# Retiming of the Pool engine's side work in the scan weave, and a split of the Tensor engine's start-up wait on prepared weights

A Trainium2 kernel in raw Bass, reviewed for correctness before it was run.

## The reference

~~~python
import numpy as np
import jax
import jax.numpy as jnp
def _softmax(x, axis=-1):
    return jax.nn.softmax(x, axis=axis)
def _gelu(x):
    return jax.nn.gelu(x, approximate=True)
def _silu(x):
    return jax.nn.silu(x)
def _sigmoid(x):
    return jax.nn.sigmoid(x)
def _layernorm(x, axis=-1, eps=1e-05):
    m = jnp.mean(x, axis=axis, keepdims=True)
    v = jnp.var(x, axis=axis, keepdims=True)
    return (x - m) / jnp.sqrt(v + eps)
def _scatter_add(tgt, idx, src, axis=0):
    return tgt.at[idx].add(src)
def _segment_sum(src, seg, n):
    return jax.ops.segment_sum(src, seg, n)
kernel_name = 'mk_decoder_postln_d1_seqx_r2_31b922'
def setup_inputs(seed: int=0):
    np.random.seed(seed)
    _w = jnp.asarray
    def _rec_inputs():
        import jax
        import jax.numpy as jnp
        _rk = jax.random.key(seed)
        x = -0.0003929 + 0.9999 * jax.random.normal(jax.random.fold_in(_rk, 1), (16, 224, 512), jnp.float32)
        _lenS = 224 - jax.random.randint(jax.random.fold_in(_rk, 7), (16,), 0, max(1, 224 // 4) + 1, jnp.int32)
        _lenS2 = 750 - jax.random.randint(jax.random.fold_in(_rk, 8), (16,), 0, max(1, 750 // 4) + 1, jnp.int32)
        _ctx_2048P = jax.random.normal(jax.random.fold_in(_rk, 11), (16, 16, 1024), jnp.float32)
        _ctx_2048c = jax.random.dirichlet(jax.random.fold_in(_rk, 511), 0.3 * jnp.ones((16,), jnp.float32), (16, 750))
        _ctx_2048t = jnp.einsum('bsk,bkd->bsd', _ctx_2048c, _ctx_2048P)
        _ctx_2048t = _ctx_2048t * jax.lax.rsqrt(jnp.mean(jnp.square(_ctx_2048t)) + 1e-12) * 0.953939
        ctx_2048 = 4.13588e-05 + 0.999923 * (_ctx_2048t + 0.3 * jax.random.normal(jax.random.fold_in(_rk, 611), (16, 750, 1024), jnp.float32))
        _validS = jnp.arange(224)[None, :] < _lenS[:, None]
        _validS2 = jnp.arange(750)[None, :] < _lenS2[:, None]
        _causal = jnp.tril(jnp.ones((224, 224), dtype=bool))
        mask_BxS2_if0 = jnp.where(jnp.ones((16, 750), dtype=bool), 4, 0).astype(jnp.int32)
        return (x, ctx_2048, mask_BxS2_if0)
    x, ctx_2048, mask_BxS2_if0 = _rec_inputs()
    def _L0_attn_setup():
        import jax, jax.numpy as jnp
        import numpy as np
        from jax import lax
        D_MODEL = 512
        D_STATE = 16
        D_CONV = 4
        EXPAND = 2
        D_INNER = EXPAND * D_MODEL
        DT_RANK = (D_MODEL + 15) // 16
        B, L = (2, 1024)
        EPS = 1e-05
        def _selective_scan(deltaA, deltaBu, Cm):
            def step(h, inp):
                dA, dBu, c = inp
                h = dA * h + dBu
                y = jnp.einsum('bdn,bn->bd', h, c)
                return (h, y)
            h0 = jnp.zeros(deltaA.shape[0:1] + deltaA.shape[2:], deltaA.dtype)
            _, ys = lax.scan(step, h0, (deltaA.transpose(1, 0, 2, 3), deltaBu.transpose(1, 0, 2, 3), Cm.transpose(1, 0, 2)))
            return ys.transpose(1, 0, 2)
        key = jax.random.key(seed)
        ks = jax.random.split(key, 12)
        s = 0.02
        x = jax.random.normal(ks[0], (B, L, D_MODEL), dtype=jnp.float32)
        norm_w = jnp.ones((D_MODEL,), dtype=jnp.float32)
        in_proj_w = jax.random.normal(ks[1], (2 * D_INNER, D_MODEL), dtype=jnp.float32) * s
        conv_w = jax.random.normal(ks[2], (D_INNER, D_CONV), dtype=jnp.float32) * 0.1
        conv_b = jax.random.normal(ks[3], (D_INNER,), dtype=jnp.float32) * 0.01
        x_proj_w = jax.random.normal(ks[4], (DT_RANK + 2 * D_STATE, D_INNER), dtype=jnp.float32) * s
        dt_proj_w = jax.random.normal(ks[5], (D_INNER, DT_RANK), dtype=jnp.float32) * 0.1
        dt_proj_b = jax.random.normal(ks[6], (D_INNER,), dtype=jnp.float32) * 0.5 - 4.0
        A_log = jnp.log(jnp.broadcast_to(jnp.arange(1, D_STATE + 1, dtype=jnp.float32), (D_INNER, D_STATE)))
        Dp = jnp.ones((D_INNER,), dtype=jnp.float32)
        out_proj_w = jax.random.normal(ks[7], (D_MODEL, D_INNER), dtype=jnp.float32) * s
        return {'x': x, 'norm_w': norm_w, 'in_proj_w': in_proj_w, 'conv_w': conv_w, 'conv_b': conv_b, 'x_proj_w': x_proj_w, 'dt_proj_w': dt_proj_w, 'dt_proj_b': dt_proj_b, 'A_log': A_log, 'Dp': Dp, 'out_proj_w': out_proj_w}
    _L0_attn_all = _L0_attn_setup()
    _L0_attn_in = {k: v for k, v in _L0_attn_all.items() if k in ('norm_w', 'in_proj_w', 'conv_w', 'conv_b', 'x_proj_w', 'dt_proj_w', 'dt_proj_b', 'A_log', 'Dp', 'out_proj_w')}
    del _L0_attn_all
    def _L0_xattn_setup():
        import jax, jax.numpy as jnp
        import numpy as np
        B, L, P = (4, 2048, 512)
        D_MODEL = 512
        D_GLOBAL = 1024
        HEADDIM = 32
        EPSILON = 0.001
        RMS_EPS = 1e-05
        def rmsnorm(x, g, eps=RMS_EPS):
            var = jnp.mean(jnp.square(x), axis=-1, keepdims=True)
            return x * jax.lax.rsqrt(var + eps) * g
        def _hnet_depool(h, h_patch_full, patch_lens):
            h_patch = h_patch_full[..., :D_MODEL]
            bsz, plen = (h_patch.shape[0], h_patch.shape[1])
            seqlen = h.shape[1]
            logp = jnp.full((bsz, plen), -EPSILON, dtype=jnp.float32)
            bidx = jnp.cumsum(patch_lens, axis=1) - 1
            boundary_mask = jnp.zeros((bsz, seqlen), dtype=jnp.int32)
            boundary_mask = boundary_mask.at[jnp.arange(bsz)[:, None], bidx].set(1)
            dt = (-jnp.log(-jnp.expm1(logp))).astype(h_patch.dtype)
            x = h_patch / dt[..., None]
            n_heads = D_MODEL // HEADDIM
            A = -jnp.ones((n_heads,), dtype=jnp.float32)
            bcoef = jnp.exp(logp).astype(h_patch.dtype)
            x4 = x.reshape(bsz, plen, n_heads, HEADDIM)
            a = jnp.exp(dt[:, :, None] * A[None, None, :])
            u = (dt * bcoef)[:, :, None, None] * x4
            a_b = jnp.broadcast_to(a[..., None], u.shape)
            def comb(lft, rgt):
                aL, uL = lft
                aR, uR = rgt
                return (aL * aR, uL * aR + uR)
            _, s = jax.lax.associative_scan(comb, (a_b, u), axis=1)
            depool = s.reshape(bsz, plen, D_MODEL)
            plug = jnp.clip(jnp.cumsum(boundary_mask, axis=1) - 1, 0, plen - 1)
            depool_out = depool[jnp.arange(bsz)[:, None], plug]
            return depool_out + h
        key = jax.random.key(seed)
        k1, k2, k3, k4 = jax.random.split(key, 4)
        embeds = jax.random.normal(k1, (B, L, D_MODEL), dtype=jnp.float32)
        patch_embeds = jax.random.normal(k2, (B, P, D_GLOBAL), dtype=jnp.float32)
        patch_lens = jnp.full((B, P), L // P, dtype=jnp.int64)
        W_in = jax.random.normal(k3, (D_MODEL, D_MODEL), dtype=jnp.float32) * 0.02
        b_in = jnp.zeros((D_MODEL,), dtype=jnp.float32)
        g_res = jnp.ones((D_MODEL,), dtype=jnp.float32)
        g_init = jnp.ones((D_GLOBAL,), dtype=jnp.float32)
        return {'embeds': embeds, 'patch_embeds': patch_embeds, 'patch_lens': patch_lens, 'W_in': W_in, 'b_in': b_in, 'g_res': g_res, 'g_init': g_init}
    _L0_xattn_all = _L0_xattn_setup()
    _L0_xattn_in = {k: v for k, v in _L0_xattn_all.items() if k in ('W_in', 'b_in', 'g_res', 'g_init')}
    del _L0_xattn_all
    def _L0_ffn_setup():
        import math
        import jax, jax.numpy as jnp
        import numpy as np
        B, S, D, F, E = (8, 1024, 512, 2048, 8)
        CAPACITY_FACTOR = 1.0
        key = jax.random.key(seed)
        k1, k2, k3, k4 = jax.random.split(key, 4)
        x = jax.random.normal(k1, (B, S, D), dtype=jnp.float32)
        Wr = jax.random.normal(k2, (D, E), dtype=jnp.float32) * (1.0 / math.sqrt(D))
        W1 = jax.random.normal(k3, (E, D, F), dtype=jnp.float32) * (1.0 / math.sqrt(D))
        W2 = jax.random.normal(k4, (E, F, D), dtype=jnp.float32) * (1.0 / math.sqrt(F))
        return {'x': x, 'Wr': Wr, 'W1': W1, 'W2': W2}
    _L0_ffn_all = _L0_ffn_setup()
    _L0_ffn_in = {k: v for k, v in _L0_ffn_all.items() if k in ('Wr', 'W1', 'W2')}
    del _L0_ffn_all
    return {'x': x, 'ctx_2048': ctx_2048, 'mask_BxS2_if0': mask_BxS2_if0, 'L0_attn_norm_w': _L0_attn_in['norm_w'], 'L0_attn_in_proj_w': _L0_attn_in['in_proj_w'], 'L0_attn_conv_w': _L0_attn_in['conv_w'], 'L0_attn_conv_b': _L0_attn_in['conv_b'], 'L0_attn_x_proj_w': _L0_attn_in['x_proj_w'], 'L0_attn_dt_proj_w': _L0_attn_in['dt_proj_w'], 'L0_attn_dt_proj_b': _L0_attn_in['dt_proj_b'], 'L0_attn_A_log': _L0_attn_in['A_log'], 'L0_attn_Dp': _L0_attn_in['Dp'], 'L0_attn_out_proj_w': _L0_attn_in['out_proj_w'], 'L0_xattn_W_in': _L0_xattn_in['W_in'], 'L0_xattn_b_in': _L0_xattn_in['b_in'], 'L0_xattn_g_res': _L0_xattn_in['g_res'], 'L0_xattn_g_init': _L0_xattn_in['g_init'], 'L0_ffn_Wr': _L0_ffn_in['Wr'], 'L0_ffn_W1': _L0_ffn_in['W1'], 'L0_ffn_W2': _L0_ffn_in['W2']}
def reference(x, ctx_2048, mask_BxS2_if0, L0_attn_norm_w, L0_attn_in_proj_w, L0_attn_conv_w, L0_attn_conv_b, L0_attn_x_proj_w, L0_attn_dt_proj_w, L0_attn_dt_proj_b, L0_attn_A_log, L0_attn_Dp, L0_attn_out_proj_w, L0_xattn_W_in, L0_xattn_b_in, L0_xattn_g_res, L0_xattn_g_init, L0_ffn_Wr, L0_ffn_W1, L0_ffn_W2):
    import jax
    import jax.numpy as jnp
    def _L0_attn_ref(x, norm_w, in_proj_w, conv_w, conv_b, x_proj_w, dt_proj_w, dt_proj_b, A_log, Dp, out_proj_w):
        import jax, jax.numpy as jnp
        import numpy as np
        from jax import lax
        D_MODEL = 512
        D_STATE = 16
        D_CONV = 4
        EXPAND = 2
        D_INNER = EXPAND * D_MODEL
        DT_RANK = (D_MODEL + 15) // 16
        B, L = (2, 1024)
        EPS = 1e-05
        def _selective_scan(deltaA, deltaBu, Cm):
            def step(h, inp):
                dA, dBu, c = inp
                h = dA * h + dBu
                y = jnp.einsum('bdn,bn->bd', h, c)
                return (h, y)
            h0 = jnp.zeros(deltaA.shape[0:1] + deltaA.shape[2:], deltaA.dtype)
            _, ys = lax.scan(step, h0, (deltaA.transpose(1, 0, 2, 3), deltaBu.transpose(1, 0, 2, 3), Cm.transpose(1, 0, 2)))
            return ys.transpose(1, 0, 2)
        d_inner, d_conv = conv_w.shape
        d_state = A_log.shape[1]
        dt_rank = dt_proj_w.shape[1]
        rms = jnp.sqrt(jnp.mean(x * x, axis=-1, keepdims=True) + EPS)
        xn = norm_w * (x / rms)
        xz = jnp.einsum('bld,ed->ble', xn, in_proj_w)
        xi, z = jnp.split(xz, 2, axis=-1)
        xc = lax.conv_general_dilated(xi.transpose(0, 2, 1), conv_w[:, None, :], (1,), [(d_conv - 1, 0)], dimension_numbers=('NCL', 'OIL', 'NCL'), feature_group_count=d_inner)
        xc = jax.nn.silu(xc.transpose(0, 2, 1) + conv_b)
        dbl = jnp.einsum('bld,ed->ble', xc, x_proj_w)
        dt, Bm, Cm = jnp.split(dbl, [dt_rank, dt_rank + d_state], axis=-1)
        delta = jax.nn.softplus(jnp.einsum('blr,dr->bld', dt, dt_proj_w) + dt_proj_b)
        A = -jnp.exp(A_log)
        deltaA = jnp.exp(delta[..., None] * A)
        deltaBu = delta[..., None] * Bm[:, :, None, :] * xc[..., None]
        y = _selective_scan(deltaA, deltaBu, Cm)
        y = y + xc * Dp
        y = y * jax.nn.silu(z)
        out = jnp.einsum('bld,ed->ble', y, out_proj_w)
        return x + out
    def _L0_xattn_ref(embeds, patch_embeds, patch_lens, W_in, b_in, g_res, g_init):
        import jax, jax.numpy as jnp
        import numpy as np
        B, L, P = (4, 2048, 512)
        D_MODEL = 512
        D_GLOBAL = 1024
        HEADDIM = 32
        EPSILON = 0.001
        RMS_EPS = 1e-05
        def rmsnorm(x, g, eps=RMS_EPS):
            var = jnp.mean(jnp.square(x), axis=-1, keepdims=True)
            return x * jax.lax.rsqrt(var + eps) * g
        def _hnet_depool(h, h_patch_full, patch_lens):
            h_patch = h_patch_full[..., :D_MODEL]
            bsz, plen = (h_patch.shape[0], h_patch.shape[1])
            seqlen = h.shape[1]
            logp = jnp.full((bsz, plen), -EPSILON, dtype=jnp.float32)
            bidx = jnp.cumsum(patch_lens, axis=1) - 1
            boundary_mask = jnp.zeros((bsz, seqlen), dtype=jnp.int32)
            boundary_mask = boundary_mask.at[jnp.arange(bsz)[:, None], bidx].set(1)
            dt = (-jnp.log(-jnp.expm1(logp))).astype(h_patch.dtype)
            x = h_patch / dt[..., None]
            n_heads = D_MODEL // HEADDIM
            A = -jnp.ones((n_heads,), dtype=jnp.float32)
            bcoef = jnp.exp(logp).astype(h_patch.dtype)
            x4 = x.reshape(bsz, plen, n_heads, HEADDIM)
            a = jnp.exp(dt[:, :, None] * A[None, None, :])
            u = (dt * bcoef)[:, :, None, None] * x4
            a_b = jnp.broadcast_to(a[..., None], u.shape)
            def comb(lft, rgt):
                aL, uL = lft
                aR, uR = rgt
                return (aL * aR, uL * aR + uR)
            _, s = jax.lax.associative_scan(comb, (a_b, u), axis=1)
            depool = s.reshape(bsz, plen, D_MODEL)
            plug = jnp.clip(jnp.cumsum(boundary_mask, axis=1) - 1, 0, plen - 1)
            depool_out = depool[jnp.arange(bsz)[:, None], plug]
            return depool_out + h
        h = rmsnorm(embeds, g_res)
        h = jnp.einsum('bld,ed->ble', h, W_in) + b_in
        h_patch = rmsnorm(patch_embeds, g_init)
        return _hnet_depool(h, h_patch, patch_lens)
    def _L0_ffn_ref(x, Wr, W1, W2):
        import math
        import jax, jax.numpy as jnp
        import numpy as np
        B, S, D, F, E = (8, 1024, 512, 2048, 8)
        CAPACITY_FACTOR = 1.0
        b, s, d = x.shape
        t = b * s
        cap = max(math.ceil(t * CAPACITY_FACTOR / E), 1)
        xf = x.reshape(t, d)
        probs = jax.nn.softmax(xf.astype(jnp.float32) @ Wr, axis=-1)
        eidx = jnp.argmax(probs, axis=-1)
        p_tok = jnp.take_along_axis(probs, eidx[:, None], axis=1)[:, 0]
        onehot = jax.nn.one_hot(eidx, E, dtype=jnp.int32)
        rank_all = jnp.cumsum(onehot, axis=0) - onehot
        rank = jnp.take_along_axis(rank_all, eidx[:, None], axis=1)[:, 0]
        keep = rank < cap
        slot = jnp.where(keep, rank, cap)
        dispatch = jnp.zeros((E, cap + 1), dtype=jnp.int32).at[eidx, slot].set(jnp.arange(t, dtype=jnp.int32))
        valid = jnp.zeros((E, cap + 1), dtype=bool).at[eidx, slot].set(keep)
        dispatch = dispatch[:, :cap]
        valid = valid[:, :cap]
        xe = xf[dispatch]
        h = jnp.maximum(jnp.einsum('ecd,edf->ecf', xe, W1), 0.0)
        ye = jnp.einsum('ecf,efd->ecd', h, W2)
        pe = p_tok[dispatch]
        ye = ye * (pe * valid.astype(ye.dtype))[:, :, None]
        y = jnp.zeros((t, d), dtype=x.dtype).at[dispatch.reshape(-1)].add(ye.reshape(E * cap, d).astype(x.dtype))
        return y.reshape(b, s, d)
    x = _layernorm(x + _L0_attn_ref(x, L0_attn_norm_w, L0_attn_in_proj_w, L0_attn_conv_w, L0_attn_conv_b, L0_attn_x_proj_w, L0_attn_dt_proj_w, L0_attn_dt_proj_b, L0_attn_A_log, L0_attn_Dp, L0_attn_out_proj_w), axis=-1)
    x = _layernorm(x + _L0_xattn_ref(x, ctx_2048, mask_BxS2_if0, L0_xattn_W_in, L0_xattn_b_in, L0_xattn_g_res, L0_xattn_g_init), axis=-1)
    x = _layernorm(x + _L0_ffn_ref(x, L0_ffn_Wr, L0_ffn_W1, L0_ffn_W2), axis=-1)
    return x
_drawn_inputs = setup_inputs
def setup_inputs(seed=0):
    import zlib
    import numpy as np
    out = dict(_drawn_inputs(seed))
    spreads = {'L0_attn_norm_w': (1.0, 0.6),
     'L0_attn_Dp': (1.0, 0.6),
     'L0_xattn_b_in': (0.0, 0.1),
     'L0_xattn_g_res': (1.0, 0.2),
     'L0_xattn_g_init': (1.0, 0.2)}
    factors = {'L0_attn_in_proj_w': 4.102,
     'L0_attn_conv_w': 4.141,
     'L0_attn_conv_b': 8.0,
     'L0_attn_x_proj_w': 8.0,
     'L0_attn_dt_proj_w': 8.0,
     'L0_attn_dt_proj_b': 8.0,
     'L0_attn_A_log': 8.0,
     'L0_attn_out_proj_w': 4.49}
    for name, (base, spread) in spreads.items():
        noise = np.random.default_rng([zlib.crc32(name.encode()), seed]).standard_normal(out[name].shape)
        drawn = base * np.exp(spread * noise) if base else spread * noise
        out[name] = jnp.asarray(drawn.astype(out[name].dtype))
    for name, factor in factors.items():
        out[name] = (out[name] * factor).astype(out[name].dtype)
    return out
~~~

## The kernel before

This version passed the check below.

Parts that the change does not touch are left out, as marked.

~~~python
def build_decoder(nc, t):
    from contextlib import ExitStack
    import concourse.bass as bass
    from concourse import mybir
    fp32, i32 = mybir.dt.float32, mybir.dt.int32
    ALU, ACT, AX = mybir.AluOpType, mybir.ActivationFunctionType, mybir.AxisListType.X
    NB, L, D = t["x"].shape
    P = 128
    H = L // 2
    DC = D // P
    DI = t["w_out"].shape[0]
    KB = DI // P
    PAIRS = KB // 2
    NS = t["a_log"].shape[1] // KB
    R = t["w_dt"].shape[0]
    DCTX = t["ctx"].shape[2]
    PL = t["patch_lens"].shape[1]
    E, _, F = t["w1"].shape
    CAP = NB * L // E
    CM = CAP // H
    FK = F // P
    ROW = D + 4
    QN = 4
    Q = NS // QN
    SLOTS = KB * Q
    SUB = QN * L
    BIG_STEP = 1e28
    NO_SLOT = 1e6
    DEPOOL_EPS = 0.001
    import math
    DEPOOL_DT = -math.log(-math.expm1(-DEPOOL_EPS))
    LAST = NB - 1
    EXP_SET, LN_SET, SILU_SET = "natural_log_exp_and_others", "natural_log", "silu_and_others"
    ctx = ExitStack()
    with ctx:
        def sb(name, shape, dt=fp32):
            return ctx.enter_context(nc.sbuf_tensor(name, shape, dt))
        def sem(name):
            return ctx.enter_context(nc.semaphore(name))
        def dram(name, shape, dt=fp32):
            return nc.dram_tensor(name, shape, dt, kind="Internal").ap()
# ... lines 42 to 45 left out
        for name, n in (
            ("bc", 2 * NS * L), ("u", 4 * SUB), ("delta", KB * L), ("dx", KB * L), ("xc", 2 * KB * L),
            ("xT", DC * L), ("xn", DC * L), ("tp", 4 * 2 * L), ("w_in", DC * 2 * DI), ("gate", 2 * KB * L),
            ("w_out", KB * D), ("w_x", KB * 2 * R), ("w_xa", DC * D), ("diag", KB * P),
            ("x_res", 2 * D), ("r", 2 * D), ("hx", 2 * D), ("hT", 2 * DC * H), ("ctx", 2 * DCTX),
        ):
# ... lines 52 to 58 left out
        u_flat = flat("u").rearrange("p (k m) -> p k m", k=4)
        delta = flat("delta").rearrange("p (k l) -> p k l", k=KB)
        dx = flat("dx").rearrange("p (k l) -> p k l", k=KB)
        xc = flat("xc").rearrange("p (w k l) -> p w k l", w=2, k=KB)
        gate = flat("gate").rearrange("p (w k l) -> p w k l", w=2, k=KB)
        xT = flat("xT").rearrange("p (c l) -> p c l", c=DC)
        xn = flat("xn").rearrange("p (c l) -> p c l", c=DC)
        tp = flat("tp").rearrange("p (i k l) -> p i k l", i=4, k=2)
        w_in = flat("w_in").rearrange("p (c e) -> p c e", c=DC)
        w_out = flat("w_out").rearrange("p (k d) -> p k d", k=KB)
        w_x = flat("w_x").rearrange("p (k r) -> p k r", k=KB)
        w_xa = flat("w_xa").rearrange("p (c d) -> p c d", c=DC)
        diag = flat("diag").rearrange("p (k m) -> p k m", k=KB)
        x_res = flat("x_res").rearrange("p (h d) -> p h d", h=2)
        r = flat("r").rearrange("p (h d) -> p h d", h=2)
# ... lines 74 to 76 left out
        HB = NB // 2
        bidx_bc = [arena[0:H, plan[n][0]:plan[n][0] + HB * PL].rearrange("p (b j) -> p b j", b=HB)
                   for n in ("bc", "x_res")]
        assert HB * PL <= plan["bc"][1] and plan["x_res"][0] + HB * PL <= size[0]
        bidx_eq = [arena[0:H, plan["delta"][0] + i * PL:plan["delta"][0] + (i + 1) * PL] for i in range(2)]
        MASKS = 2 * NB
# ... lines 83 to 96 left out
        NCST = t["cst"].shape[1]
# ... lines 98 to 109 left out
        w_dt = sb("w_dt_sb", [R, DI])
        small = sb("small", [P, KB * NS + KB * 4 + 4 * KB + 2 * DC])
        at[0] = 0
        def part(n):
            at[0] += n
            return small[:, at[0] - n:at[0]]
        a_neg = part(KB * NS)
        conv_w = part(KB * 4).rearrange("p (k w) -> p k w", k=KB)
        conv_b, dt_b, d_skip, _ = part(KB), part(KB), part(KB), part(KB)
        norm_w, g_res = part(DC), part(DC)
        g_bc = sb("g_bc", [H, D])
# ... lines 121 to 143 left out
        ring = ctx.enter_context(nc.psum_tensor("ring", [P, 2, 1024], fp32))
        yb = [ctx.enter_context(nc.psum_tensor(f"y{i}", [P, 512], fp32)) for i in range(2)]
        wb = [ctx.enter_context(nc.psum_tensor(f"work{i}", [P, 512], fp32)) for i in range(2)]
# ... lines 147 to 151 left out
        s_cst, s_small, s_win, s_wrest, s_pl, s_bidx, s_bidx_bc, s_prefill = map(sem, (
            "cst_loaded", "small_loaded", "w_in_loaded", "rest_loaded", "patch_lens_loaded", "bidx_stored",
            "bidx_loaded", "slots_prefilled"))
        s_pat, s_plstep, s_mask, s_weights, s_a0, s_aneg = map(sem, (
            "prefill_pattern", "patch_step", "mask_ready", "weights_scaled", "a_exp", "a_ready"))
        xT_loaded, sq_ready, lnv_ready, rinv_ready, xn_ready = map(sem, (
# ... lines 158 to 179 left out
        def need(eng, s, value):
            if not isinstance(value, int) or value > 0:
                eng.wait_ge(s, value)
        def apart(eng):
            eng.sem_inc(wait_kept, 1)
        BANKS = (("ssq", "plug", "dt2", "out1", "xi0", "xi2", "rank", "t0", "t1", "xp", "dt0", "dt1", "xatt0"),
                 ("out0", "dt3", "tx0", "tx1", "rt", "xi1", "xi3", "z0", "z1", "z2", "z3", "xatt1"))
        AHEAD = {"ssq": 1, "xi0": 1, "xi1": 1, "xi2": 1, "xi3": 1, "xp": 1, "dt0": 1, "dt1": 1,
# ... lines 188 to 196 left out
        def job(step, name):
            k = bank_of[name]
            if isinstance(step, int):
                return k, base_of[step][k] + jobs_of[step][k].index(name)
            m = len(BANKS[k])
# ... lines 202 to 209 left out
        def stages(step):
            if isinstance(step, int):
                return 0 <= step + 1 < NB, 0 <= step < NB, 0 <= step - 1 < NB, 0 <= step - 2 < NB
            return True, True, True, True
        NEVER = 10 ** 6
# ... lines 215 to 234 left out
        def _(sp):
# ... lines 236 to 259 left out
            def body(b, par):
                pro, scan, epi, tail = stages(b)
                if pro:
                    nxt = b + 1
                    if not isinstance(b, int) or b + 2 < NB:
                        sp.wait_ge(xn_ready, nxt + 1)
                        apart(sp)
# ... lines 267 to 327 left out
        def _(act):
# ... lines 329 to 397 left out
            def taps(b, par, j, i):
                nxt = b + 1
                if i == 0:
                    if j == 0:
                        need(act, delta_done, nxt * 4)
                    need(act, conv_done, nxt * 4 + j)
                    if j == 0 and (not isinstance(b, int) or b >= 1):
                        act.wait_ge(sum_done, b * SLOTS)
                bank, free = job_full(act, b, f"xi{j}")
# ... lines 407 to 413 left out
            def z_copied(b, par, j):
                if j == 0 and stages(b)[2]:
                    k, n = job(b, "out1")
                    act.wait_ge(w_full[k], n + 1)
# ... lines 418 to 517 left out
                    bank, free = job_full(act, b, "xp")
                    nc.scalar.activation(dbl[:], bank[0:2 * R, 0:L], ACT.Copy).then_inc(free, 1)
                    z_copied(b, par, 1)
                    yield 26
                    softplus(b, nxt, 0)
                    z_copied(b, par, 2)
                    yield 28
                    softplus(b, nxt, 1)
                    z_copied(b, par, 3)
            def body(b, par):
                def main(s):
                    k, q = s // Q, s % Q
                    need(act, p_ready, b * SLOTS + (s - 1))
                    if s % (2 * Q) == 0:
                        act.wait_ge(delta_done, b * 4 + (s // (2 * Q) + 1))
                    for i in range(QN):
                        n = k * NS + q * QN + i
                        last = nc.scalar.activation(ring[:, s % 2, i * L:(i + 1) * L], delta[:, k, :], ACT.Exp,
                                                    scale=a_neg[:, n:n + 1])
                    last.then_inc(decay_ready, 1)
                woven(side(b, par), main, stages(b)[1])
            run_steps(act, body)
            def expert(e):
                for m in range(CM):
                    act.wait_ge(t_full, e * CM + (m + 1))
                    nc.scalar.activation(xeT[:, :, m * H:(m + 1) * H], yb[m % 2][:, 0:DC * H].rearrange("p (c n) -> p c n", c=DC),
                                         ACT.Copy).then_inc(t_free, 1)
                for f in range(0, FK, 2):
                    act.wait_ge(h_full, e * FK + (f + 1))
                    nc.scalar.activation(h_moe[:, f, :], h_bank[f % 4][:, 0:CAP], ACT.Relu).then_inc(h_free_act, 1)
                for m in range(CM):
                    n = e * (2 * CM) + 2 * m
                    act.wait_ge(mm_step, e * (3 * CM) + (3 * m + 2))
                    nc.scalar.activation(mln[:, 2:3], mln[:, 1:2], ACT.Ln, bias=eps[0:H]).then_inc(me_step, 1)
                    act.wait_ge(me_step, n + 1)
                    nc.scalar.activation(mln[:, 3:4], mln[:, 2:3], ACT.Exp, scale=-0.5).then_inc(me_step, 1)
            with act.Fori(0, E) as i:
                expert(i)
        @block.gpsimd
        def _(pool):
            def conv(tt, j, par):
                pair = xc[:, par, 2 * j:2 * j + 2, :]
                for s in range(1, 4):
                    if s > 1:
                        pool.wait_ge(cv_step, tt * 8 + (2 * j + s - 1))
                    ins = nc.gpsimd.tensor_tensor(pair[:, :, s:L], pair[:, :, s:L], tp[:, s, :, 0:L - s], ALU.add)
                    ins.then_inc(cv_step if s < 3 else conv_done, 1)
            def make_delta(tt, j, par, first):
                n = tt * 16 + 4 * j
                if not first:
                    pool.wait_ge(decay_ready, tt * SLOTS - SLOTS + 2 * Q * (j + 1))
                elif j == 0:
                    pool.wait_ge(s_mask, MASKS)
                pool.wait_ge(sp_ready, tt * 4 + (j + 1))
                nc.gpsimd.tensor_tensor(tp[:, 3], tp[:, 3], tp[:, 1], ALU.add).then_inc(dl_step, 1)
                pool.wait_ge(dl_step, n + 1)
                nc.gpsimd.tensor_tensor(tp[:, 3], tp[:, 3], tp[:, 2], ALU.add).then_inc(dl_step, 1)
                pool.wait_ge(dl_step, n + 2)
                pair = delta[:, 2 * j:2 * j + 2, :]
                nc.gpsimd.tensor_tensor(pair, tp[:, 3], tp[:, 0], ALU.add).then_inc(dl_step, 1)
                pool.wait_ge(dl_step, n + 3)
                nc.gpsimd.tensor_tensor(dx[:, 2 * j:2 * j + 2, :], pair, xc[:, par, 2 * j:2 * j + 2, :], ALU.mult).then_inc(dl_step, 1)
                pool.wait_ge(dl_step, n + 4)
                apart(pool)
                nc.gpsimd.memset(pair[:, :, 0:1], BIG_STEP).then_inc(delta_done, 1)
            def side(b, par):
                pro, scan, epi, tail = stages(b)
                nxt, e, e2 = b + 1, b - 1, b - 2
                if pro:
                    yield 5
                    pool.wait_ge(rinv_ready, nxt + 1)
                    nc.gpsimd.tensor_tensor(xn, xT, rinv[:, 1:2, :].to_broadcast([P, DC, L]), ALU.mult).then_inc(xn_ready, 1)
                if scan:
                    yield 8
                    make_delta(b, 2, par, isinstance(b, int) and b == 0)
                    yield 10
                    make_delta(b, 3, par, isinstance(b, int) and b == 0)
                if epi:
                    yield 13
                    pool.wait_ge(ctx_step, e * 10 + 10)
                    if isinstance(b, int) and b == 1:
                        pool.wait_ge(s_wrest, 16 * 8)
                    v = ctxt[0:H, :, 0:D]
                    nc.gpsimd.tensor_tensor(v, v, g_bc[:].unsqueeze(1).to_broadcast([H, 2, D]), ALU.mult).then_inc(ctx_ready, 1)
                if pro:
                    for j in range(PAIRS):
                        yield 15 + 2 * j
                        job_copied(pool, b, f"xi{j}")
                        conv(nxt, j, 1 - par)
                if tail:
                    yield 22
                    if isinstance(b, int) and b == 2:
                        pool.wait_ge(s_prefill, 16)
                    pool.wait_ge(rt_step, e2 * 20 + 20)
                    apart(pool)
                    for h in range(2):
                        nc.gpsimd.indirect_dma_start(
                            out=xe_dram, out_offset=bass.IndirectOffsetOnAxis(ap=slot_i[:, h:h + 1], axis=0),
                            in_=x2e[:, h, :], in_offset=None, bounds_check=E * CAP - 1, oob_is_err=False,
                        ).then_inc(scattered, 16)
                if pro:
                    yield 28
                    pool.wait_ge(xc_ready, nxt + 1)
                    make_delta(nxt, 0, 1 - par, isinstance(b, int) and b == -1)
                    yield 30
                    make_delta(nxt, 1, 1 - par, isinstance(b, int) and b == -1)
            def body(b, par):
                def main(s):
                    k, q = s // Q, s % Q
                    need(pool, sum_done, b * SLOTS + (s - 3))
                    if s < Q:
                        pool.wait_ge(bc_loaded[q], b * 32 + 32)
                    if s % (2 * Q) == 0:
                        pool.wait_ge(delta_done, b * 4 + (s // (2 * Q) + 1))
                    nc.gpsimd.tensor_tensor(u[:, s % 4], dx[:, k:k + 1, :].to_broadcast([P, QN, L]),
                                            bc[:, 0, q * QN:(q + 1) * QN, :], ALU.mult).then_inc(u_ready, 1)
                woven(side(b, par), main, stages(b)[1])
            run_steps(pool, body)
            pool.wait_ge(out0_stored, NB * 32)
            def expert(e, par):
                pool.wait_ge(ids_ready, e + 1)
                for m in range(CM):
                    pool.wait_ge(mm_step, e * (3 * CM) + (3 * m + 3))
                    apart(pool)
                    nc.gpsimd.indirect_dma_start(
                        out=out_rows, out_offset=bass.IndirectOffsetOnAxis(ap=ids[:, par, m:m + 1], axis=0),
                        in_=res[m % 2], in_offset=None, bounds_check=NB * L - 1, oob_is_err=False,
                    ).then_inc(out_scattered[m % 2], 16)
            with pool.Fori(0, E - 1, 2) as i:
                expert(i, 0)
                expert(i + 1, 1)
        @block.vector
        def _(dve):
            step = [0]
            def pl(ins):
                step[0] += 1
                ins.then_inc(s_plstep, 1)
                dve.wait_ge(s_plstep, step[0])
            nc.vector.memset(x2e[:], 0.0).then_inc(s_pat, 1)
            dve.wait_ge(s_pat, 1)
            nc.vector.memset(x2e[:, :, D + 1:D + 2], NO_SLOT).then_inc(s_pat, 1)
            nc.vector.memset(oh_sum[:], 0.0)
            nc.vector.memset(pl_z, 0.0)
            dve.wait_ge(s_pl, 16)
            pl(nc.vector.tensor_copy(pl_w, pl_i[:]))
            pl(nc.vector.tensor_tensor_scan(pl_f, pl_w, pl_z, -1.0, ALU.add, ALU.add))
            pl(nc.vector.tensor_scalar(pl_w, pl_f, 0.0, float(L), ALU.is_lt, ALU.mult))
            pl(nc.vector.tensor_tensor(pl_f, pl_f, pl_w, ALU.add))
            dve.wait_ge(s_small, 16)
            dve.wait_ge(s_cst, 16)
            dve.wait_ge(s_win, 16 * DC)
            for c in range(DC):
                nc.vector.tensor_scalar(w_in[:, c, :], w_in[:, c, :], norm_w[:, c:c + 1], None, ALU.mult).then_inc(s_weights, 1)
            for k in range(KB):
                nc.vector.tensor_scalar(diag[:, k, :], ident, d_skip[:, k:k + 1], None, ALU.mult).then_inc(s_weights, 1)
            nc.vector.tensor_copy(token[:], token0[0:H]).then_inc(s_weights, 1)
            dve.wait_ge(s_bidx_bc, 32)
            for b in range(NB):
                for c in range(2):
                    need(dve, s_mask, 2 * b + c - 1)
                    nc.vector.tensor_scalar(bidx_eq[c], bidx_bc[b // HB][:, b % HB, :], s_iota[0:H, c:c + 1], None,
                                            ALU.is_equal, ALU.max, accum_out=mask[:, c, b:b + 1]).then_inc(s_mask, 1)
            dve.wait_ge(s_wrest, 16 * 8)
            for c in range(DC):
                nc.vector.tensor_scalar(w_xa[:, c, :], w_xa[:, c, :], g_res[:, c:c + 1], None, ALU.mult).then_inc(s_weights, 1)
            dve.wait_ge(s_mask, MASKS)
            def moments(e, k, h, step_of, name):
                job_copied(dve, step_of, name)
                n = e * 16 + 4 * k
                nc.vector.bn_stats(st[:], r[0:H, h]).then_inc(mv_step, 1)
                dve.wait_ge(mv_step, n + 1)
                apart(dve)
                nc.vector.bn_aggr(ln[:, k, 0:2], st[:]).then_inc(mv_step, 1)
            def normalise(e, k, h, out):
# ... lines 692 to 709 left out
            def side(b, par):
# ... lines 711 to 718 left out
                if tail:
                    yield 1
                    if isinstance(b, int) and b == 2:
                        dve.wait_ge(s_prefill, 16)
                    need(dve, scattered, e2 * 32)
# ... lines 724 to 809 left out
                woven(side(b, par), main, stages(b)[1])
            run_steps(dve, body)
            def expert(e, par):
                dve.wait_ge(row_loaded[par], (e - par) * 8 + 16)
                nc.vector.tensor_copy(ids[:, par, :], xrow[par][0:H, :, D + 1]).then_inc(ids_ready, 1)
                for f in range(1, FK, 2):
                    dve.wait_ge(h_full, e * FK + (f + 1))
                    nc.vector.tensor_scalar(h_moe[:, f, :], h_bank[f % 4][:, 0:CAP], 0.0, None, ALU.max).then_inc(h_free_dve, 1)
                for m in range(CM):
                    n = e * (3 * CM) + 3 * m
                    dve.wait_ge(o_full, e * CM + (m + 1))
                    if m >= 2 or not isinstance(e, int) or e > 0:
                        dve.wait_ge(out_scattered[m % 2], e * (8 * CM) + 16 * (m // 2))
                    rr = res[m % 2]
                    nc.vector.scalar_tensor_tensor(rr, wb[m % 2][0:H, 0:D], xrow[par][0:H, m, D:D + 1], xrow[par][0:H, m, 0:D],
                                                   ALU.mult, ALU.add).then_inc(o_free, 1)
                    dve.wait_ge(o_free, e * CM + (m + 1))
                    nc.vector.bn_stats(mst[:], rr).then_inc(mm_step, 1)
                    dve.wait_ge(mm_step, n + 1)
                    apart(dve)
                    nc.vector.bn_aggr(mln[:, 0:2], mst[:]).then_inc(mm_step, 1)
                    dve.wait_ge(me_step, e * (2 * CM) + (2 * m + 2))
                    nc.vector.tensor_scalar(rr, rr, mln[:, 0:1], mln[:, 3:4], ALU.subtract, ALU.mult).then_inc(mm_step, 1)
            expert(0, 0)
            expert(1, 1)
            with dve.Fori(2, E - 1, 2) as i:
                expert(i, 0)
                expert(i + 1, 1)
        @block.tensor
        def _(pe):
            def start_job(step, name):
                k, n = job(step, name)
                need(pe, w_free[k], n)
                return wb[k], w_full[k]
            def transposes(step, name, src):
                bank, full = start_job(step, name)
                for c in range(DC):
                    last = nc.tensor.transpose(bank[:, c * H:(c + 1) * H], src[:, c * P:(c + 1) * P], ident[0:H, 0:H])
                last.then_inc(full, 1)
            def in_project(step, name, j, half):
                bank, full = start_job(step, name)
                for i in range(2):
                    for c in range(DC):
                        o = half * DI + (2 * j + i) * P
                        last = nc.tensor.matmul(bank[:, i * L:(i + 1) * L], w_in[:, c, o:o + P], xn[:, c, :],
                                                start=(c == 0), stop=(c == DC - 1))
                    if i == 0:
                        yield
                last.then_inc(full, 1)
            def dt_project(step, j, tt):
                bank, full = start_job(step, f"dt{j}")
                job_k = (step - 1, "xp") if j >= 2 else (step, "xp")
                job_copied(pe, *job_k)
                for i in range(2):
                    o = (2 * j + i) * P
                    last = nc.tensor.matmul(bank[:, i * L:(i + 1) * L], w_dt[0:R, o:o + P], dbl[0:R, :], start=True, stop=True)
                last.then_inc(full, 1)
            def out_project(b, par, h):
                bank, full = start_job(b, f"out{h}")
                for k in range(KB):
                    if k == 0 or k == KB - 2:
                        pe.wait_ge(y_done, b * PAIRS - (k == 0))
                    last = nc.tensor.matmul(bank[0:H, 0:D], gate[:, 1 - par, k, h * H:(h + 1) * H], w_out[:, k, :],
                                            start=(k == 0), stop=(k == KB - 1))
                    if k % 2 and k < KB - 1:
                        yield
                last.then_inc(full, 1)
            def cross(b, h):
                e = b - 1
                bank, full = start_job(b, f"xatt{h}")
                o = bank[0:H, 0:D]
                job_copied(pe, b, f"t{h}")
                for c in range(DC):
                    nc.tensor.matmul(o, hT[:, h, c, :], w_xa[:, c, :], start=(c == 0), stop=False)
                    if c == 1:
                        yield
                pe.wait_ge(g_ready, e + 1)
                pe.wait_ge(ctx_ready, e + 1)
                yield
                for c in range(h + 1):
                    rows = H + (c == 0)
                    last = nc.tensor.matmul(o, decay[0:rows, c, h * H:(h + 1) * H], ctxt[0:rows, c, 0:D], start=False, stop=(c == h))
                last.then_inc(full, 1)
            def side(b, par):
                pro, scan, epi, tail = stages(b)
                nxt, e, e2 = b + 1, b - 1, b - 2
                def patches_to_here():
                    bank, full = start_job(b, "plug")
                    pe.wait_ge(kk_step, e * 4 + 1)
                    for c in range(2):
                        last = nc.tensor.matmul(bank[0:H, 0:L], mask_b[:, c:c + 1].to_broadcast([H, H]), upto[0:H, c, :],
                                                start=(c == 0), stop=(c == 1))
                    last.then_inc(full, 1)
                def small_ones(slot):
                    if epi and slot == 2:
                        patches_to_here()
                    if scan and slot == 4:
                        dt_project(b, 2, b)
                    if scan and slot == 6:
                        dt_project(b, 3, b)
                    if tail and slot == 8:
                        pe.wait_ge(mv_step, e2 * 16 + (4 * 2 + 3))
                        transposes(b, "tx0", x2e[:, 0])
                def x_pair(name, j, half, slot):
                    yield slot
                    for _ in in_project(b, name, j, half):
                        yield slot + 1
                if pro:
                    yield 0
                    bank, full = start_job(b, "ssq")
                    pe.wait_ge(sq_ready, nxt + 1)
                    for c in range(DC):
                        last = nc.tensor.matmul(bank[:, 0:L], ones, xn[:, c, :], start=(c == 0), stop=(c == DC - 1))
                    last.then_inc(full, 1)
                out = [out_project(b, par, 0), out_project(b, par, 1)] if epi else []
                for slot in range(1, 9):
                    yield slot
                    if epi:
                        next(out[slot // 5], None)
                    small_ones(slot)
                if tail:
                    yield 9
                    pe.wait_ge(mv_step, e2 * 16 + (4 * 3 + 3))
                    transposes(b, "tx1", x2e[:, 1])
                    yield 10
                    bank, full = start_job(b, "rt")
                    for h in range(2):
                        job_copied(pe, b, f"tx{h}")
                        for c in range(DC):
                            last = nc.tensor.matmul(bank[0:H, h * E:(h + 1) * E], hT[:, h, c, :], wr[:, c, :],
                                                    start=(c == 0), stop=(c == DC - 1))
                    last.then_inc(full, 1)
                if pro:
                    yield 10
                    pe.wait_ge(xn_ready, nxt + 1)
                    yield from x_pair("xi0", 0, 0, 10)
                    yield from x_pair("xi1", 1, 0, 12)
                    yield from x_pair("xi2", 2, 0, 14)
                    yield from x_pair("xi3", 3, 0, 16)
                if tail:
                    yield 17
                    bank, full = start_job(b, "rank")
                    pe.wait_ge(rt_step, e2 * 20 + 5)
                    o0, o1 = bank[0:H, 0:E], bank[0:H, E:2 * E]
                    nc.tensor.matmul(o0, ones[0:H, 0:H], oh_sum[:], start=True, stop=False)
                    nc.tensor.matmul(o0, before[0:H, :], lg[:, 3, 0, :], start=False, stop=True)
                    nc.tensor.matmul(o1, ones[0:H, 0:H], oh_sum[:], start=True, stop=False)
                    nc.tensor.matmul(o1, ones[0:H, 0:H], lg[:, 3, 0, :], start=False, stop=False)
                    nc.tensor.matmul(o1, before[0:H, :], lg[:, 3, 1, :], start=False, stop=True).then_inc(full, 1)
                if epi:
                    yield 19
                    pe.wait_ge(hx_ready, e * 2 + 1)
                    transposes(b, "t0", hx[0:H, 0])
                if pro:
                    yield from x_pair("z0", 0, 1, 19)
                if epi:
                    yield 20
                    pe.wait_ge(hx_ready, e * 2 + 2)
                    transposes(b, "t1", hx[0:H, 1])
                if pro:
                    yield 21
                    bank, full = start_job(b, "xp")
                    pe.wait_ge(xc_ready, nxt + 1)
                    for k in range(KB):
                        last = nc.tensor.matmul(bank[0:2 * R, 0:L], w_x[:, k, :], xc[:, 1 - par, k, :], start=(k == 0), stop=(k == KB - 1))
                    last.then_inc(full, 1)
                    yield from x_pair("z1", 1, 1, 21)
                    yield 23
                    dt_project(b, 0, nxt)
                    yield from x_pair("z2", 2, 1, 23)
                    yield 25
                    dt_project(b, 1, nxt)
                    yield from x_pair("z3", 3, 1, 25)
                if epi:
                    for h in range(2):
                        yield 27 + 2 * h
                        for k, _ in enumerate(cross(b, h)):
                            yield 28 + 2 * h + k
            def body(b, par):
                def main(s):
                    k, q = s // Q, s % Q
                    o = yb[(k // 2) % 2][:, (k % 2) * L:(k % 2 + 1) * L]
                    if q == 0:
                        if s == 0:
                            pe.wait_ge(xc_ready, b + 1)
                        if k % 2 == 0:
                            need(pe, y_done, b * PAIRS + (k // 2 - 1))
                        nc.tensor.matmul(o, diag[:, k, :], xc[:, par, k, :], start=True, stop=False)
                    pe.wait_ge(p_ready, b * SLOTS + (s + 1))
                    for i in range(QN):
                        last = nc.tensor.matmul(o, ident, u[:, s % 4, i, :], start=False, stop=(q == Q - 1 and i == QN - 1))
                    last.then_inc(sum_done, 1)
                woven(side(b, par), main, stages(b)[1])
            pe.wait_ge(s_cst, 16)
            pe.wait_ge(s_weights, 2 * DC + KB + 1)
            run_steps(pe, body)
            def expert(e, par):
                pe.wait_ge(row_loaded[par], (e - par) * 8 + 16)
                for m in range(CM):
                    if m >= 2 or not isinstance(e, int) or e > 0:
                        pe.wait_ge(t_free, e * CM + (m - 1))
                    for c in range(DC):
                        last = nc.tensor.transpose(yb[m % 2][:, c * H:(c + 1) * H], xrow[par][0:H, m, c * P:(c + 1) * P], ident[0:H, 0:H])
                    last.then_inc(t_full, 1)
                pe.wait_ge(t_free, e * CM + CM)
                pe.wait_ge(w1_loaded[par], (e - par) * 8 + 16)
                for f in range(FK):
                    if f >= 4 or not isinstance(e, int) or e > 0:
                        pe.wait_ge(h_free_dve if f % 2 else h_free_act, e * (FK // 2) + (f // 2 - 1))
                    for c in range(DC):
                        last = nc.tensor.matmul(h_bank[f % 4][:, 0:CAP], w1[par][:, c, f * P:(f + 1) * P], xeT[:, c, :],
                                                start=(c == 0), stop=(c == DC - 1))
                    last.then_inc(h_full, 1)
                pe.wait_ge(w2_loaded[par], (e - par) * 8 + 16)
                for m in range(CM):
                    if m >= 2 or not isinstance(e, int) or e > 0:
                        pe.wait_ge(o_free, e * CM + (m - 1))
                    for f in range(FK):
                        if m == 0:
                            pe.wait_ge(h_free_dve if f % 2 else h_free_act, e * (FK // 2) + (f // 2 + 1))
                        last = nc.tensor.matmul(wb[m % 2][0:H, 0:D], h_moe[:, f, m * H:(m + 1) * H], w2[par][:, f, :],
                                                start=(f == 0), stop=(f == FK - 1))
                    last.then_inc(o_full, 1)
            expert(0, 0)
            expert(1, 1)
            with pe.Fori(2, E - 1, 2) as i:
                expert(i, 0)
                expert(i + 1, 1)
def kernel(**inputs):
    import numpy as np
    import concourse.bacc as bacc
    from concourse import mybir
    from concourse.bass_utils import run_bass_kernel_spmd
    g = {k: np.asarray(v) for k, v in inputs.items()}
    NB, L, D = g["x"].shape
    P, H, E = 128, L // 2, g["L0_ffn_Wr"].shape[1]
    def cols(v):
        return v.reshape(-1, P, *v.shape[1:]).swapaxes(0, 1).reshape(P, -1)
    tok = np.arange(L)
    cst = np.zeros((P, 2 * P + H + 2 * L + 4 * E + 6), np.float32)
    rows = np.arange(H)
    upto = (rows[:, None, None] + H * np.arange(2)[None, :, None] <= tok[None, None, :]).reshape(H, 2 * L)
    o = 0
    for block in (np.eye(P), np.ones((P, P)), rows[:, None] < rows[None, :], upto,
                  np.tile(np.arange(E), (H, 2)), np.tile(np.arange(E) + E, (H, 2)),
                  rows[:, None] + H * np.arange(2)[None, :], rows[:, None] + H * np.arange(2)[None, :],
                  np.full((P, 1), 1e-5), np.full((P, 1), -0.001)):
        cst[:block.shape[0], o:o + block.shape[1]] = block
        o += block.shape[1]
    arrays = {
        "x": g["x"],
        "xT": g["x"].reshape(NB * L, D).T,
        "ctx": g["ctx_2048"],
        "patch_lens": g["mask_BxS2_if0"],
        "w_in": g["L0_attn_in_proj_w"].T,
        "w_x": g["L0_attn_x_proj_w"].T,
        "w_dt": g["L0_attn_dt_proj_w"].T,
        "w_out": g["L0_attn_out_proj_w"].T,
        "w_xa": g["L0_xattn_W_in"].T,
        "b_in": g["L0_xattn_b_in"][None, :],
        "g_init": g["L0_xattn_g_init"][:D],
        "wr": g["L0_ffn_Wr"],
        "w1": g["L0_ffn_W1"],
        "w2": g["L0_ffn_W2"],
# ... lines 1074 to 1080 left out
    t = {k: nc.dram_tensor(f"in_{k}", v.shape, mybir.dt.from_np(v.dtype), kind="ExternalInput").ap() for k, v in arrays.items()}
    t["out"] = nc.dram_tensor("out", (NB, L, D), mybir.dt.float32, kind="ExternalOutput").ap()
# ... lines 1083 to 1087 left out
~~~

## The change

The Pool engine's side tasks (normalising xn, building delta, the context gain, the convolution adds, the scatter, the next delta) move one or two slots later in the 32-slot weave, so that Pool spends less time blocked before its scan products. The Tensor engine no longer waits at start for every prepared weight. It starts once w_in, the diagonal skip matrices and the token column are ready, and waits for the g_res-scaled w_xa only in `cross` of step 1, where that weight is first used. The first batch's prologue can then overlap the Vector engine's mask building.

~~~diff
--- before.py
+++ after.py
@@ -583,30 +583,30 @@
             def side(b, par):
                 pro, scan, epi, tail = stages(b)
                 nxt, e, e2 = b + 1, b - 1, b - 2
                 if pro:
-                    yield 5
+                    yield 6
                     pool.wait_ge(rinv_ready, nxt + 1)
                     nc.gpsimd.tensor_tensor(xn, xT, rinv[:, 1:2, :].to_broadcast([P, DC, L]), ALU.mult).then_inc(xn_ready, 1)
                 if scan:
-                    yield 8
+                    yield 9
                     make_delta(b, 2, par, isinstance(b, int) and b == 0)
-                    yield 10
+                    yield 12
                     make_delta(b, 3, par, isinstance(b, int) and b == 0)
                 if epi:
-                    yield 13
+                    yield 14
                     pool.wait_ge(ctx_step, e * 10 + 10)
                     if isinstance(b, int) and b == 1:
                         pool.wait_ge(s_wrest, 16 * 8)
                     v = ctxt[0:H, :, 0:D]
                     nc.gpsimd.tensor_tensor(v, v, g_bc[:].unsqueeze(1).to_broadcast([H, 2, D]), ALU.mult).then_inc(ctx_ready, 1)
                 if pro:
                     for j in range(PAIRS):
-                        yield 15 + 2 * j
+                        yield 16 + 2 * j
                         job_copied(pool, b, f"xi{j}")
                         conv(nxt, j, 1 - par)
                 if tail:
-                    yield 22
+                    yield 24
                     if isinstance(b, int) and b == 2:
                         pool.wait_ge(s_prefill, 16)
                     pool.wait_ge(rt_step, e2 * 20 + 20)
                     apart(pool)
@@ -615,12 +615,12 @@
                             out=xe_dram, out_offset=bass.IndirectOffsetOnAxis(ap=slot_i[:, h:h + 1], axis=0),
                             in_=x2e[:, h, :], in_offset=None, bounds_check=E * CAP - 1, oob_is_err=False,
                         ).then_inc(scattered, 16)
                 if pro:
-                    yield 28
+                    yield 29
                     pool.wait_ge(xc_ready, nxt + 1)
                     make_delta(nxt, 0, 1 - par, isinstance(b, int) and b == -1)
-                    yield 30
+                    yield 31
                     make_delta(nxt, 1, 1 - par, isinstance(b, int) and b == -1)
             def body(b, par):
                 def main(s):
                     k, q = s // Q, s % Q
@@ -875,8 +875,10 @@
                         yield
                 last.then_inc(full, 1)
             def cross(b, h):
                 e = b - 1
+                if isinstance(b, int) and b == 1:
+                    pe.wait_ge(s_weights, 2 * DC + KB + 1)
                 bank, full = start_job(b, f"xatt{h}")
                 o = bank[0:H, 0:D]
                 job_copied(pe, b, f"t{h}")
                 for c in range(DC):
@@ -1000,9 +1002,9 @@
                         last = nc.tensor.matmul(o, ident, u[:, s % 4, i, :], start=False, stop=(q == Q - 1 and i == QN - 1))
                     last.then_inc(sum_done, 1)
                 woven(side(b, par), main, stages(b)[1])
             pe.wait_ge(s_cst, 16)
-            pe.wait_ge(s_weights, 2 * DC + KB + 1)
+            pe.wait_ge(s_weights, DC + KB + 1)
             run_steps(pe, body)
             def expert(e, par):
                 pe.wait_ge(row_loaded[par], (e - par) * 8 + 16)
                 for m in range(CM):
~~~

## The check

The check is the build for the chip, then a run in the instruction-level simulator with its race detector on. The run must end, and the outputs must be finite and agree with the reference within bounds. The ways it can end:

A. it passes
B. a data race: two accesses to the same memory (SBUF, PSUM or DRAM) that nothing orders, a PSUM bank conflict among them
C. a semaphore race: a wait that different increments can meet, or an increment or clear that is not ordered with a wait and can change what the wait sees
D. deadlock or hang: instructions wait on each other for ever, whether the build finds the cycle, the simulator stops, or the run times out
E. NaN or inf turns up in an output or on the way
F. wrong values: finite, but they differ from the reference by more than the check allows
G. a read of memory that was never written or still holds another tile's data, or an access out of bounds
H. the build refuses the kernel: no space, an operand or instruction that the hardware rules do not allow, or a check of the builder such as low-precision accumulation
I. the chip stops the program with an error

## The review, before the run

Sizes: D=512, L=224, DC=4, KB=8, NS=16, QN=4, Q=4, SLOTS=32, MASKS=32.

**Start-up wait on PE (highest risk).** The Vector engine increments `s_weights` in this order: 4 for w_in, 8 for diag and 1 for token, making 13. It then waits on `s_bidx_bc`, issues 32 mask ops, runs `dve.wait_ge(s_wrest, 16 * 8)`, and adds 4 for w_xa, making 17. PE used to wait for 17 and now waits for `DC + KB + 1` = 13. The count is right for w_in, diag and token. w_xa is covered by the wait for 17 in `cross`. The first epilogue is b=1, which other engines also treat as an integer step, so that wait is emitted.

The old wait also carried something implicit. Reaching 17 proved that the Vector engine had passed `s_wrest >= 128`. PE itself never waits on `s_wrest`. Yet it reads `w_x` in job "xp" and `w_dt` in `dt_project`, both already in step -1. It reads `w_out` at b=1 and `wr` at b=2. Of the load semaphores named, only `s_wrest` fits w_x and w_dt: `s_small` and `s_cst` are waited at 16, one DMA each, and `s_win` is DC loads of w_in. The Trainium skill's DMA page says that only the full completion increment shows that the data landed.

Another path in step -1 would have to run through the Vector engine's `run_steps`, which starts after `s_wrest` and `s_mask`:
- `xn_ready` comes from Pool, which waits on `rinv_ready`.
- `xi` banks are freed by ACT in `taps`; `conv_done` comes from Pool.
- `xc_ready` looks like ACT's silu.
- `sq_ready` is in code not shown. If the Vector engine makes the squares, everything after "ssq" is ordered behind `s_wrest` and the change is harmless but gains nothing. If ACT makes them, nothing orders the w_x and w_dt loads before PE's matmuls. The split only pays off in the second case.

**Arena aliases.** `bidx_bc` overlays bc and x_res through ctx; `bidx_eq` overlays delta. PE's old wait also held step -1 behind the masks. Pool keeps its explicit `pool.wait_ge(s_mask, MASKS)` before the first delta write. SP's first bc and x_res/ctx loads need the same guard and are not visible. w_out and wr are safe: by b=1 PE has waited on `p_ready`, a Vector product of step 0.

**Pool retiming.**
- Slots remain ascending: 6, 9, 12, 14, 16/18/20/22, 24, 29, 31. The relative order of side tasks sharing `tp` is unchanged, so `dl_step`, `cv_step`, `conv_done` and `delta_done` counts are unchanged.
- delta pairs 2 and 3 are made at slots 9 and 12, and first needed at s=16 and s=24. Safe.
- Deadlock: conv 0 at slot 16 follows main(16), which needs `sum_done` 13 for this step, hence ACT's main(12). PE finishes xi0 around slot 11 and ACT's later taps come after that. Margin is thinner by one slot, but positive.
- conv 3 at slot 22 follows main(22), which needs 19 sums; PE's "xp" stands at 21. Safe.
- delta 0 of the next step at 29 follows main(29), which needs 26 sums. ACT's softplus 1 stands at 28, so ACT has passed main(25). Safe.
- delta 1 at 31 is inside the 32 slots; PE's cross already yields 31.
- The scatter at 24 still waits for `rt_step`; the Vector engine reuses x2e only after `scattered`.

**Other.** `s_weights` has one producer and monotone waits, so no semaphore ambiguity. Shapes, PSUM groups and arithmetic are unchanged. If the loads land early, values would still be right and only the missing order would show.

Least trust: `pe.wait_ge(s_weights, DC + KB + 1)` against the step -1 reads `w_x[:, k, :]` and `w_dt[0:R, o:o + P]`.

A 0.37, B 0.51, C 0.02, D 0.04, E 0.01, F 0.01, G 0.03, H 0.005, I 0.005

Forecast: B.

## The result

The version failed with a data race.

~~~text
RaceCondition: Single-core race (core 0)
READ(arena) without proper synchronization with prior op WRITE(arena) that updates rest_loaded to 16, but this READ only waited on rest_loaded >= 0. The prior op is SDMA packets on HWDGE queue of SP (qSPDynamicHW) engines 0,1,2,3,4,5,6,7,8,9,10,11,12,13,14,15 (#11 on engine 0).
Prior Instruction I-65 :  SP DMACopy out=[dt.float32@arena_set+37376:[[46976, 128], [64, 8], [1, 64]]] in=[dt.float32@in_w_x_set:[[64, 128], [8192, 8], [1, 64]]] queue=qSPDynamicHW mode=Copy oob_is_err=True cce_op=AluOpType.bypass single_packet=False ant_dge_precooked=True  update:S[rest_loaded]+=16
Current Instruction I-6917 :  PE Matmult wait:S[xc_ready]>=1 out=[dt.float32@work0_set:[[512, 64], [1, 224]]] in=[dt.float32@arena_set+14336:[[46976, 128], [1, 224]], dt.float32@arena_set+37376:[[46976, 128], [1, 64]]] start_tensor_calc=True stop_tensor_calc=False tile_size=(128, 64) tile_position=(0, 0) 
~~~

## The repair

A later version passed the same check. Against the failing version:

~~~diff
--- before.py
+++ after.py
@@ -965,18 +965,20 @@
                 if pro:
                     yield from x_pair("z0", 0, 1, 19)
                 if epi:
                     yield 20
                     pe.wait_ge(hx_ready, e * 2 + 2)
                     transposes(b, "t1", hx[0:H, 1])
                 if pro:
                     yield 21
                     bank, full = start_job(b, "xp")
+                    if isinstance(b, int) and b == -1:
+                        pe.wait_ge(s_wrest, 16 * 8)
                     pe.wait_ge(xc_ready, nxt + 1)
                     for k in range(KB):
                         last = nc.tensor.matmul(bank[0:2 * R, 0:L], w_x[:, k, :], xc[:, 1 - par, k, :], start=(k == 0), stop=(k == KB - 1))
                     last.then_inc(full, 1)
                     yield from x_pair("z1", 1, 1, 21)
                     yield 23
                     dt_project(b, 0, nxt)
                     yield from x_pair("z2", 2, 1, 23)
                     yield 25
~~~

## Why

**The fault.** The Tensor engine's start-up wait went from `pe.wait_ge(s_weights, 2 * DC + KB + 1)` to `pe.wait_ge(s_weights, DC + KB + 1)`. With DC = 4 and KB = 8, that is from 17 to 13. The Vector engine adds 4 for w_in, 8 for diag and 1 for token, which makes 13. It then waits on `s_bidx_bc`, runs the mask instructions, passes `dve.wait_ge(s_wrest, 16 * 8)`, and only then adds the last 4 for w_xa.

The old count therefore proved, among other things, that w_xa was scaled, and that the eight DMAs that `16 * 8` counts on `s_wrest` had completed. The printed PE block of the version before has no wait on `s_wrest`, yet that version passed. Its PE reads were ordered behind those loads through `s_weights`. At 13 this second proof is gone. The new wait in `cross` restores 17 only at step 1, after the first use of w_x.

**The message.**
- The write is the SP DMA from `in_w_x_set` into `arena_set+37376`, 8 blocks of 64 per partition. That is w_x, with KB = 8 and 2R = 64. It updates `rest_loaded`, the name of `s_wrest`, to 16.
- The read is a PE matmul into `work0` with 64 output partitions and 224 columns. Its second operand is 64 columns at the same address 37376.
- `wait:S[xc_ready]>=1` fits `pe.wait_ge(xc_ready, nxt + 1)` with nxt = 0, so b = -1. `start_tensor_calc=True` with `stop_tensor_calc=False` is k = 0. This is the first matmul of the "xp" job in the prologue step.
- "only waited on rest_loaded >= 0" says that no order from that DMA reached PE. The `xc_ready` chain evidently brought none in step -1.

**The repair.** The only lines added are `if isinstance(b, int) and b == -1:` and `pe.wait_ge(s_wrest, 16 * 8)`, before the "xp" matmuls. The value 128 is the same total that the Vector engine waits for. Reaching it means that the eight loads that `16 * 8` counts on that semaphore are complete, w_x included, whatever order they finish in. The wait precedes the reported read in PE program order, and b = -1 holds the earliest "xp". This is a cure: PE now waits for the data itself, and later PE reads of anything loaded on `s_wrest` are covered as well. The start-up wait stays at 13, so PE may still begin the earlier prologue jobs before these loads finish.

**Lines not involved.** The Pool slot changes remain in the version that passed, and so does the wait for 17 in `cross`. That wait is right for w_xa but comes too late for w_x.

**Not settled.** The message reports one race. The DMA list is left out, so whether `w_dt` is loaded on `s_wrest`, and whether its reads in `dt_project` would have been reported next, is not shown. Nor is it shown whether the bytes of w_x had landed when the matmul ran, so no wrong value is shown.

## On a chip

It could do harm: a matmul that reads w_x before its DMA has landed would take old bytes of the arena and give a wrong "xp" result with no error raised. The Trainium skill's page "DMA: Bandwidth & Descriptors" states that only the full completion count shows the data has landed, and the failing code waits for no such count on this path. How often the load would actually be late is not shown; when it lands early the values are right.

## The review in hindsight

The forecast was right, and so was the place. The deciding step was to ask what the old count proved besides its named weights: "Reaching 17 proved that the Vector engine had passed `s_wrest >= 128`." The review then listed the PE reads of step -1 that lost this order and named `w_x[:, k, :]`, which is the read in the message.

One step was too narrow. "Another path in step -1 would have to run through the Vector engine's `run_steps`" leaves out a wait on `s_wrest` in ACT or SP lines that are not printed; such a wait could also have ordered the loads. The message shows that no such path reached PE. The review rightly left open who makes `sq_ready`, and its 0.37 for a pass reflects that.

It treated w_dt as equally exposed; the run reports only w_x and does not confirm this. Its clearing of the Pool retiming agrees with the later version, which keeps those slots and passes.

## What to carry to other kernels

When a wait is lowered or moved later, list everything its old value proved, including the waits that the producer passed before its last increments. For each consumer after the wait, find the first read of every loaded buffer and name the wait that still orders its DMA. A new wait beside one buffer's first use does not cover other buffers that are used earlier. If the order was only indirect and the change removes it, put a wait on the load's own full count before the first read.
